# A change to a kernel

A Trainium2 kernel in raw Bass. Each change is traced through the code before it is run; then its result is given, and at the end why.

## The kernel

This version passes the check below. Parts that the changes do not touch are left out, as marked.

~~~python
import itertools
from contextlib import ExitStack
import concourse.bass as bass
from concourse import mybir
ALU = mybir.AluOpType
ACT = mybir.ActivationFunctionType
AX = mybir.AxisListType.X
F32 = mybir.dt.float32
F16 = mybir.dt.float16
BF16 = mybir.dt.bfloat16
I32 = mybir.dt.int32
U16 = mybir.dt.uint16
# ... lines 13 to 15 left out
E = 53125
D = 256
NP = 125
NT = N // NP
EC = E // NP
HEADS = 4
# ... lines 22 to 29 left out
PAIR = 256
PAIRS = (E + NT * (PAIR - 1)) // PAIR
COLS = 2 * PAIRS
GRP = 8
GROUPS = COLS // GRP
TILES_B = (E + NT * 127) // 128
GROUPS_B = (TILES_B + GRP - 1) // GRP
COLS_B = GROUPS_B * GRP
QUADS = GRP // 2
DEEP = 3
# ... lines 40 to 46 stand in the diff
RANK_PHASE = MARK_PHASES + TOTAL_PHASES
B_PHASE = 16
B_STEPS = 17
B_END = B_PHASE + 2 * B_STEPS
# ... lines 51 to 56 stand in the diff
AW = 260
U5 = 5
SPANS = ((0, 112), (112, NP))
# ... lines 60 to 63 left out
LOW = 2048
# ... lines 65 to 71 left out
MOE_TILES = (2 * N + EXP * 127) // 128
MOE_BODY = 14
# ... lines 74 to 83 left out
    def up(self):
        self.n += 1
        return 1
class Floor:
    def __init__(self, nc, at):
        self.nc, self.at = nc, at
    def tile(self, name, shape, dt=F32):
        size = 2 if dt in (F16, BF16, U16) else 4
        for n in shape[1:]:
            size *= n
        t = self.nc.alloc_sbuf_tensor_at(name, list(shape), dt, offset=self.at)
        self.at += (size + 31) // 32 * 32
        assert self.at <= 229344, (name, self.at)
        return t
def build(nc, x, src, dst, etype, W, a_l, a_r, wr, br, w1, b1, w2, b2,
          self_W, self_b, rel_W, router, mw1, mb1, mw2, mb2, out):
    ctx = ExitStack()
    sem = lambda name: ctx.enter_context(nc.semaphore(name))
    sems = lambda name, n: [sem(f"{name}_{k}") for k in range(n)]
    ps = ctx.enter_context(nc.psum_tensor("ps", [128, 8, 512], F32))
# ... lines 104 to 111 stand in the diff
    ident, ones, before, upto, lower, iota_n = (base.tile(n, [128, 128]) for n in ("ident", "ones", "before", "upto", "lower", "iota_n"))
    iota_c, iota_r = base.tile("iota_c", [128, COLS], F16), base.tile("iota_r", [128, 128], F16)
    zeros_e = base.tile("zeros_e", [128, NT * CHAINS + 1], F16)
    row_f = base.tile("row_f", [128, 1])
    xa = base.tile("xa", [NP, NT, D])
    acc = base.tile("acc", [NP, NT * AW])
    acc3 = acc[:, :].rearrange("p (t c) -> p t c", c=AW)
    gath = base.tile("gath", [128, RING, AW])
    hot_at = base.at
# ... lines 121 to 126 left out
    words = {"a": 1, "b": 2}
    unit, units, cols = {"a": PAIR, "b": 128}, {"a": PAIRS, "b": COLS_B}, {"a": COLS, "b": COLS_B}
    local = {g: base.tile(f"local_{g}", [128, cols[g]]) for g in "ab"}
    index = {g: base.tile(f"index_{g}", [128, cols[g]], I32) for g in "ab"}
    acc_at = {g: base.tile(f"acc_at_{g}", [1, units[g]], I32) for g in "ab"}
# ... lines 132 to 135 left out
    low = Floor(nc, base.at)
    keys = {g: low.tile(f"key_{g}", [NP, EC], I32) for g in "ab"}
# ... lines 138 to 147 left out
    plan = {g: low.tile(f"plan_{g}", [NP, 4, EC]) for g in "ab"}
    plans_at = low.at
    src_f, dst_f, typed_f, tmp_e = (low.tile(n, [NP, EC]) for n in ("src_f", "dst_f", "typed_f", "tmp_e"))
    tile_f, pos = ({g: low.tile(f"{n}_{g}", [NP, EC]) for g in "ab"} for n in ("tile_f", "pos"))
    local_f = low.tile("local_f", [NP, EC])
    key_f, oth_f = {"a": src_f, "b": dst_f}, {"a": dst_f, "b": typed_f}
    above_b, mark_b, unmark_b, ones_b = (low.tile(n, [128, 128], BF16) for n in ("above_b", "mark_b", "unmark_b", "ones_b"))
    early = {"a": Floor(nc, hot_at), "b": Floor(nc, h_at)}
    totals = {g: early[g].tile(f"totals_{g}", [1, NT, CHAINS]) for g in "ab"}
    prefix = {g: early[g].tile(f"prefix_{g}", [1, NT * CHAINS + 1]) for g in "ab"}
    bases = {g: early[g].tile(f"bases_{g}", [1, NT, CHAINS]) for g in "ab"}
    cnt, whole, shift = (low.tile(n, [1, NT]) for n in ("cnt", "whole", "shift"))
    ends = low.tile("ends", [1, 2, NT])
    end_col = low.tile("end_col", [NT, 2])
    reach = {g: early[g].tile(f"reach_{g}", [NT, units[g]]) for g in "ab"}
    plans_end = low.at
    unit_tile = low.tile("unit_tile", [1, COLS_B])
    assert early["a"].at <= hot_at + 4 * RING * NP and early["b"].at <= h_end
    in_tile = {g: m.bitcast(BF16)[:, 0:NT * EC].rearrange("p (q e) -> p q e", e=EC) for g, m in (
        ("a", acc[:, :]), ("b", xa[:, :, :].rearrange("p t d -> p (t d)")))}
# ... lines 168 to 175 stand in the diff
    hot_t = low.tile("hot_t", [NP, 2, GRP, 128], BF16)
    hle = low.tile("hle", [128, 2, GRP * HEADS])
    score = low.tile("score", [128, 2, 2, GRP * HEADS])
    expo = low.tile("expo", [128, 2, GRP * HEADS])
    mid = Floor(nc, base.at)
    wide = mid.tile("wide", [128, NT * D])
    self_s = mid.tile("self_s", [128, 2, D])
    sb_s = mid.tile("sb_s", [NP, D])
    moe_at = mid.at
# ... lines 185 to 187 left out
    mid.at = plans_at
# ... lines 189 to 199 left out
    br_s = mid.tile("br_s", [NP, 1])
    assert b1_s_at >= low.at
    junk_d = mid.tile("junk_d", [NP, D])
    digits = mid.tile("digits", [128, len(CHOICE)], I32)
    found, tried, digit = (mid.tile(n, [128, 1], I32) for n in ("found", "tried", "digit"))
    votes, chosen, positive, sign, wanted, limit = (mid.tile(n, [128, 1]) for n in ("votes", "chosen", "positive", "sign", "wanted", "limit"))
    over, level, run = (mid.tile(n, [NP, NT]) for n in ("over", "level", "run"))
    junk = hot[:, :, :].rearrange("p s n -> p (s n)").bitcast(BF16)[:, 0:N]
    dinv = mid.tile("dinv", [NP, NT, HEADS])
# ... lines 209 to 215 stand in the diff
    mw2_s = end.tile("mw2_s", [128, EXP * 2 * D])
    r_s = end.tile("r_s", [EXP, D])
# ... lines 218 to 232 left out
    at_w1, at_w2 = (end.tile(n, [1, MOE_TILES], I32) for n in ("at_w1", "at_w2"))
# ... lines 234 to 238 left out
    hot_er = gath[:, :, :].rearrange("p s c -> p (s c)")[0:NP, 0:NT * 128].bitcast(F16).rearrange("p (j r) -> p j r", r=128)
    hot_ec = wide[0:NP, 0:2 * NT * MOE_TILES].bitcast(F16).rearrange("p (k t v c) -> p k t v c", k=2, v=2, c=MOE_TILES)
    w1_flat = w1b[:, :, :].rearrange("p e n -> p (e n)")
# ... lines 242 to 248 stand in the diff
    rank_made, rank_read = sem("rank_made"), sem("rank_read")
    ends_turned, reach_ready, reach_summed = sem("ends_turned"), sem("reach_ready"), sem("reach_summed")
    planned, slots_ready, tail_spread = sem("sorts_planned"), sem("slots_ready"), sem("tail_spread")
    var_ready, root_done, norm_ready = sem("var_ready"), sem("root_done"), sem("norm_ready")
# ... lines 253 to 261 stand in the diff
    parts_ready, gm_ready = sem("hl_parts_ready"), sem("gm_ready")
    s_gath = sems("gathered", RING)
    hot_ready, hot_turned, hot_copied = sem("hot_ready"), sem("hot_turned"), sem("hot_copied")
    picked, pick_summed, scored, exp_done = sem("picked"), sem("pick_summed"), sem("scored"), sem("exp_done")
    rows_weighed = sem("rows_weighed")
    summed = {g: sem(f"pairs_summed_{g}") for g in "ab"}
    added = {g: sem(f"pairs_added_{g}") for g in "ab"}
    acc_normed, x1_made, x_added, dotted = sem("acc_normed"), sem("x1_made"), sem("x_added"), sem("dotted")
    wcol_ready, wcol_turned, wrow_ready, w_stored, wall_in = (
        sem(n) for n in ("wcol_ready", "wcol_turned", "wrow_ready", "w_stored", "wall_in"))
    up_made, gelu_done, down_made, ffn_copied, b2_added, x2_made = (
        sem(n) for n in ("up_made", "gelu_done", "down_made", "ffn_copied", "b2_added", "x2_made"))
    y_made, y_copied = sem("y_made"), sem("y_copied")
    rel_hot, self_made, self_added = sem("rel_hot"), sem("self_made"), sem("self_added")
    rs_turned, rt_copied = sem("rs_turned"), sem("rt_copied")
    third_summed, x3_made, router_centered = sem("third_summed"), sem("x3_made"), sem("router_centered")
    logit_made, logit_ready, prob_exp = (sem(n) for n in ("logit_made", "logit_ready", "prob_exp"))
    routed, route_made = sem("routed"), sem("route_made")
    er_col, er_row, er_hot, nodes_made = (sem(n) for n in ("er_col", "er_row", "er_hot", "nodes_made"))
    moe_ready = sem("moe_ready")
    turned, first_done, second_done, gelu_e, rows_in, staged, y_done = (
        sem(n) for n in ("turned", "first_done", "second_done", "gelu_e", "rows_in", "staged", "y_done"))
    y_put = sems("y_put", MOE_BODY)
    y_in, combined, out_stored = sems("y_in", SETS), sem("combined"), sem("out_stored")
    iota_p = ps[:, 3, 0:128]
# ... lines 287 to 307 left out
    def setup_pool(p):
        p.memset(ones[:, :], 1.0).then_inc(pool_step, pn.up())
        p.wait_ge(pool_step, pn.n)
        for tile, op, cm in ((ident, ALU.is_equal, -1), (before, ALU.is_gt, -1), (upto, ALU.is_ge, -1), (lower, ALU.is_gt, 1)):
            p.affine_select(tile[:, :], ones[:, :], pattern=[[-cm, 128]], compare_op=op, fill=0.0, base=0, channel_multiplier=cm)
        for tile, n in ((iota_c, COLS), (iota_r, 128), (iota_n, 128)):
            p.iota(tile[:, :], [[1, n]], base=0, channel_multiplier=0, allow_small_or_imprecise_dtypes=True)
        p.iota(row_f[:, :], [[1, 1]], base=0, channel_multiplier=1, allow_small_or_imprecise_dtypes=True)
        p.iota(away[:, :], [[1, 1]], base=0, channel_multiplier=AWAY, allow_small_or_imprecise_dtypes=True)
        p.memset(ones_b[:, :], 1.0)
        p.memset(prefix["a"][:, 0:1], 0.0)
# ... lines 319 to 324 stand in the diff
        s.dma_start(keys["b"][:, :], ev(dst)).then_inc(dst_in, 16)
        for lo, hi in SPANS:
            s.dma_start(xa[lo:hi, :, :], x_rows[lo:hi, :, :]).then_inc(x_in, 16)
        s.dma_start(type_i[:, :], ev(etype)).then_inc(typ_in, 16)
# ... lines 329 to 335 stand in the diff
            for k, a in ((0, a_r), (4, a_l)):
                s.dma_start(a_bd[(h % 2) * HD:(h % 2 + 1) * HD, h // 2, k + h:k + h + 1],
                            a[0, h, :].rearrange("(d o) -> d o", o=1)).then_inc(a_in, 16)
    plan_bank = lambda g, h: ps[:, {"a": 4, "b": 6}[g] + h, :]
    def marks_vector(v):
        v.wait_ge(pool_ready, CONSTS)
# ... lines 342 to 357 left out
    def chain_bases(v, g, n):
        v.wait_ge(totals_made, n + 1)
        for h, (lo, m) in enumerate(CHAIN_HALVES):
# ... lines 361 to 378 left out
        v.scalar_tensor_tensor(shift[:, :], shift[:, :], float(unit[g]), first[:, :, 0], ALU.mult, ALU.subtract).then_inc(vector_step, vn.up())
        v.wait_ge(vector_step, vn.n)
        v.tensor_tensor(bases[g][:, :, :], first, shift[:, :].unsqueeze(2).to_broadcast([1, NT, CHAINS]), ALU.add).then_inc(bases_ready, 1)
    def chain_totals(t, g, n, half):
        lo, m = CHAIN_HALVES[half]
# ... lines 384 to 389 left out
    def rank_step(t, g, n, i):
# ... lines 391 to 394 left out
        for h, (lo, m) in enumerate(CHAIN_HALVES):
# ... lines 396 to 401 left out
            t.matmul(bank, mark_b[0:NP, 0:NP], at(i), start=False, stop=(i == PSTEPS - 1), skip_group_check=True).then_inc(rank_made, 1)
    def read_rank(v, g, n, i):
        for h, (lo, m) in enumerate(CHAIN_HALVES):
# ... lines 405 to 407 left out
    def finish_places(v, g, n):
        v.wait_ge(rank_read, 2 * PSTEPS * (n + 1))
        row, column = plan[g][:, 0, :], plan[g][:, 1, :]
        v.tensor_scalar(column, pos[g][:, :], 1.0 / 128, -63.5 / 128, ALU.mult, ALU.add)
        v.scalar_tensor_tensor(local_f[:, :], tile_f[g][:, :], -float(NP), key_f[g][:, :], ALU.mult, ALU.add).then_inc(vector_step, vn.up())
        v.wait_ge(vector_step, vn.n)
        v.tensor_scalar(column, column, BIG, BIG, ALU.add, ALU.subtract).then_inc(vector_step, vn.up())
        v.wait_ge(vector_step, vn.n)
# ... lines 416 to 431 stand in the diff
        v.wait_ge(vector_step, vn.n)
        v.tensor_scalar(tmp_e[:, :], tmp_e[:, :], BIG, BIG, ALU.add, ALU.subtract).then_inc(vector_step, vn.up())
        v.wait_ge(vector_step, vn.n)
        v.scalar_tensor_tensor(pay2, tmp_e[:, :], -float(LOW), oth_f["b"][:, :], ALU.mult, ALU.add)
        v.tensor_scalar(local_f[:, :], local_f[:, :], 1.0, None, ALU.add).then_inc(vector_step, vn.up())
# ... lines 437 to 444 stand in the diff
        t.matmul(plan_bank(g, 0)[0:NT, 0:1], ends[:, n, :], ones[0:1, 0:1], start=True, stop=True).then_inc(ends_turned, 1)
    def unit_tiles_tensor(t, g, n):
        t.wait_ge(reach_ready, n + 1)
        t.matmul(plan_bank(g, 0)[0:1, 0:units[g]], ones[0:NT, 0:1], reach[g][:, :], start=True, stop=True).then_inc(reach_summed, 1)
    def reach_vector(v, g, n):
# ... lines 450 to 452 left out
        v.tensor_scalar(reach[g][:, :], iota_c[0:NT, 0:units[g]], -MARK / unit[g], end_col[:, n:n + 1], ALU.add, ALU.is_ge).then_inc(reach_ready, 1)
    def unit_tiles_vector(v, g, n):
        v.wait_ge(reach_summed, n + 1)
        tiles = unit_tile[:, 0:units[g]]
        v.tensor_scalar(tiles, plan_bank(g, 0)[0:1, 0:units[g]], float(NT - 1), None, ALU.min).then_inc(vector_step, vn.up())
# ... lines 458 to 460 left out
        v.tensor_scalar(acc_at[g][:, :], tiles, float(AW), None, ALU.mult).then_inc(vector_step, vn.up())
# ... lines 462 to 487 left out
    def h_steps_scalar(a):
        a.wait_ge(norm_ready, 1)
        for step in range(H_SLOTS):
            t = step
            if t < NT:
                if t >= U5:
                    a.wait_ge(x_turned, t - U5 + 1)
                a.activation(xs[:, t % U5, :], flat(xa, t), ACT.Identity, bias=nmr[:, t:t + 1], scale=rstd[:, t:t + 1]).then_inc(x_normed, 1)
# ... lines 496 to 502 left out
            if t >= 0:
# ... lines 504 to 507 left out
                if t == 0:
                    a.wait_ge(pool_ready, HRL)
                a.copy(hrl[0:NP, t, :], ps[0:NP, 2 + t % 2, D:264]).then_inc(h_copied, 1)
            yield
    def h_weights_tensor(t_eng):
        t_eng.wait_ge(pool_ready, CONSTS)
# ... lines 514 to 543 left out
            yield
    def h_sync(s):
        for t in range(NT):
# ... lines 547 to 598 stand in the diff
    def close_sort(t, g):
        for k in range(words[g]):
            ins = t.matmul(ps[:, 6 + k, 0:COLS], zeros_e[0:NP, 0:128], iota_c[0:NP, :], start=False, stop=True, skip_group_check=True)
        ins.then_inc(sort_closed, 1)
    def unpack_words(v):
        word, low_i = hi_s[:, :], local["a"][:, :].bitcast(I32)
        v.wait_ge(sort_closed, 1)
        v.wait_ge(words_back, 16)
        v.tensor_tensor(word, word, ps[:, 6, 0:COLS], ALU.add).then_inc(vector_step, vn.up())
        v.wait_ge(vector_step, vn.n)
        v.tensor_scalar(index["a"][:, :], word.bitcast(I32), 20, LOW, ALU.logical_shift_right, ALU.bitwise_and)
        v.tensor_scalar(low_i, word.bitcast(I32), 13, LOW - 1, ALU.logical_shift_right, ALU.bitwise_and).then_inc(vector_step, vn.up())
        v.wait_ge(vector_step, vn.n)
        v.tensor_tensor(index["a"][:, :], index["a"][:, :], low_i, ALU.bitwise_or).then_inc(slots_ready, 1)
        v.tensor_scalar(word.bitcast(I32), word.bitcast(I32), 24, 127, ALU.logical_shift_right, ALU.bitwise_and).then_inc(vector_step, vn.up())
        v.wait_ge(vector_step, vn.n)
        v.tensor_scalar(local["a"][:, :], word.bitcast(I32), -2.0, None, ALU.add).then_inc(vector_step, vn.up())
# ... lines 616 to 627 left out
    def sort_a_pool(p):
        p.wait_ge(words_ready, 1)
        p.wait_ge(slots_cleared, 64)
        for c in range(SENT):
            if c >= RING:
                p.wait_ge(s_gath[c % RING], 16 * (c // RING))
            p.indirect_dma_start(slot_tab, bass.IndirectOffsetOnAxis(ap=sent_to[:, c:c + 1], axis=0),
                                 sent_word[:, c:c + 1], None).then_inc(s_gath[c % RING], 16)
    def send_words(p, lo, hi):
        if lo == 0:
            p.wait_ge(words_ready, 2)
        for c in range(lo, hi):
            slot = c % RING
            p.wait_ge(s_gath[slot], 16 * (sent_by(slot) + groups_in(slot) + c // RING))
            p.indirect_dma_start(slot_tab_b, bass.IndirectOffsetOnAxis(ap=sent_to_b[:, c:c + 1], axis=0),
                                 sent_word_b[:, c:c + 1], None).then_inc(s_gath[slot], 16)
# ... lines 644 to 650 stand in the diff
        v.wait_ge(vector_step, vn.n)
        v.tensor_tensor(index["b"][:, :], index["b"][:, :], high_b[:, :], ALU.bitwise_or)
        v.tensor_scalar(hi_b[:, :], hi_b[:, :], 0, 127, ALU.logical_shift_right, ALU.bitwise_and).then_inc(vector_step, vn.up())
        v.wait_ge(vector_step, vn.n)
        v.tensor_scalar(high_b[:, :].bitcast(F32), hi_b[:, :], 0.0, None, ALU.add).then_inc(vector_step, vn.up())
# ... lines 656 to 662 stand in the diff
    def left_scores(v):
        parts = hl_parts[:, :].rearrange("p (t h c) -> p t h c", t=NT, h=HEADS)
# ... lines 665 to 676 left out
    def front_vector(v):
# ... lines 678 to 697 left out
        v.wait_ge(vector_step, vn.n)
        norm_sums(v, ALL)
# ... lines 700 to 707 stand in the diff
                unit_tiles_vector(v, "a", 0)
            if i == A_STEPS - 2:
                left_scores(v)
        unpack_words(v)
    def front_scalar(a):
        a.wait_ge(pool_ready, CONSTS)
        h_weights_scalar(a)
        norm_root(a, 1, ALL)
        a.wait_ge(planned, 1)
# ... lines 717 to 723 stand in the diff
        for half in range(2):
            chain_totals(t, "a", 0, half)
# ... lines 726 to 729 left out
        t.wait_ge(planned, 1)
        open_sort(t, "a")
# ... lines 732 to 738 stand in the diff
        close_sort(t, "a")
    def plan_b_vector(v, k):
        if k < MARK_PHASES:
            per = -(-NT // MARK_PHASES)
            if k == 0:
                v.wait_ge(typ_in, 16)
                v.tensor_copy(tmp_e[:, :], type_i[:, :]).then_inc(vector_step, vn.up())
                v.wait_ge(vector_step, vn.n)
                yield
                v.scalar_tensor_tensor(typed_f[:, :], tmp_e[:, :], float(N), src_f[:, :], ALU.mult, ALU.add)
                v.memset(prefix["b"][:, 0:1], 0.0)
                tile_numbers(v, "b")
                v.wait_ge(x_normed, NT)
                yield
            for q in range(k * per, min(NT, (k + 1) * per)):
                mark_tiles(v, "b", q, q + 1)
                yield
        elif k == RANK_PHASE:
            for _ in range(3):
                yield
            chain_bases(v, "b", 1)
# ... lines 760 to 771 left out
    def plan_b_tensor(t, k, late):
# ... lines 773 to 782 left out
        if k == B_PHASE and not late:
            t.wait_ge(planned, 2)
            open_sort(t, "b")
    def gather_group(p, k, table, width, g):
        per = GRP * 128 // unit[g]
        if k == TAIL:
            p.wait_ge(tail_spread, words[g])
# ... lines 790 to 797 left out
    def attention_pool(p):
        p.wait_ge(gm_ready, 1)
        p.partition_all_reduce(gmax[:, :], gm[:, :], 128, RMAX).then_inc(pool_ready, 1)
# ... lines 801 to 805 left out
    def spread_tail(v, g):
        at = slice(GRP * TAIL, cols[g])
        rows = {"a": hi_s.bitcast(I32), "b": high_b}[g][:, 0:cols[g] - GRP * TAIL]
        v.tensor_scalar(rows, local[g][:, at], 0.0, away[:, 0:1], ALU.is_lt, ALU.mult).then_inc(vector_step, vn.up())
        v.wait_ge(vector_step, vn.n)
        v.tensor_tensor(index[g][:, at], index[g][:, at], rows, ALU.add).then_inc(tail_spread, 1)
    def one_hots(v, k, g, ready):
        if k >= DEEP:
            v.wait_ge(summed[g], GRP * 128 // unit[g] * (k - DEEP + 1))
        at = local[g][:, k * GRP:(k + 1) * GRP]
        v.tensor_tensor(hot[:, ring(k):ring(k) + GRP, :], iota_p[:, 0:NP].unsqueeze(1).to_broadcast([128, GRP, NP]),
                        at.unsqueeze(2).to_broadcast([128, GRP, NP]), ALU.is_equal).then_inc(ready, 1)
# ... lines 818 to 821 left out
        at = acc[:, bass.ds(offset, width)]
# ... lines 823 to 832 left out
    def attention_vector(v):
        hr_max = gmax[:, :].unsqueeze(1).to_broadcast([128, GRP, HEADS])
        v.wait_ge(slots_ready, 1)
        v.wait_ge(pool_ready, GMAX)
        v.tensor_copy(iota_p, iota_n[:, :]).then_inc(vector_step, vn.up())
        v.wait_ge(vector_step, vn.n)
        for k in range(2):
            one_hots(v, k, "a", hot_ready)
        v.memset(acc[:, :], 0.0).then_inc(vector_step, vn.up())
# ... lines 842 to 848 stand in the diff
            v.wait_ge(pick_summed, k + 1)
            v.tensor_tensor(rows3(score[:, g, 1, :]), rows3(hle[:, g, :]), hr_max, ALU.add)
# ... lines 851 to 853 left out
            next(steps, None)
# ... lines 855 to 865 left out
            for half in range(2):
                rows = gath[:, lo + 4 * half:lo + 4 * half + 4, 0:D].rearrange("p s (h d) -> p s h d", h=HEADS)
                by = weight_p(g)[:, 4 * half:4 * half + 4, :]
                v.tensor_tensor(rows, rows, by.unsqueeze(3).to_broadcast([128, 4, HEADS, HD]), ALU.mult).then_inc(rows_weighed, 1)
# ... lines 870 to 889 left out
    def attention_scalar(a):
        for k in range(2):
            copy_hots(a, k)
        for k in range(GROUPS):
            lo = ring(k)
            a.wait_ge(scored, k + 1)
# ... lines 896 to 902 stand in the diff
    def turn_hots(t, k):
        t.wait_ge(hot_ready, k + 1)
# ... lines 905 to 910 left out
    def attention_tensor(t):
# ... lines 912 to 915 left out
        for k in range(-1, GROUPS):
# ... lines 917 to 930 left out
            for half in range(2):
# ... lines 932 to 934 left out
                if half == 0:
                    plan_b_tensor(t, k, 1)
# ... lines 937 to 943 stand in the diff
    def ffn_sync(s):
        bcast = lambda row, k: row.rearrange("(o d) -> o d", o=1).to_broadcast([k, row.shape[0]])
# ... lines 946 to 948 left out
        phase = iter(range(B_PHASE + 2, GROUPS, 2))
        beside = lambda: s.wait_ge(added["a"], QUADS * next(phase) + 2)
        for i in range(SETS):
            beside()
            for lo, hi in SPANS:
                s.dma_start(xa[lo:hi, set_of(i), :], x_rows[lo:hi, set_of(i), :]).then_inc(x_in, 16)
# ... lines 955 to 987 left out
    def choose_vector(v):
# ... lines 989 to 991 left out
        for r, (_, low_bit) in enumerate(CHOICE):
# ... lines 993 to 996 left out
        v.tensor_scalar(run[:, :], w_col[:, :], 0.0, None, ALU.is_ge, ALU.add, accum_out=votes[0:NP, :]).then_inc(wcol_ready, 1)
        v.wait_ge(wcol_turned, 1)
        v.tensor_scalar(positive[:, :], ps[:, 7, 0:1], TOPK - 0.5, None, ALU.is_ge).then_inc(vector_step, vn.up())
# ... lines 1000 to 1007 left out
        for r, (bits, low_bit) in enumerate(CHOICE):
            v.tensor_tensor(tried[:, :], digits[:, r:r + 1], found[:, :], ALU.bitwise_or).then_inc(vector_step, vn.up())
            step()
            v.tensor_scalar(junk, w_all[:, :], tried[:, :].bitcast(F32), None, ALU.is_ge, ALU.add, accum_out=votes[:, :]).then_inc(vector_step, vn.up())
            step()
            v.tensor_scalar(chosen[:, :], votes[:, :], wanted[:, 0:1], None, ALU.is_ge).then_inc(wcol_ready, 1)
            v.wait_ge(wcol_turned, 3 + r)
            v.tensor_scalar(digit[:, :], ps[:, 7, 256 + r:257 + r], -1.0, float(2 ** low_bit), ALU.add, ALU.mult).then_inc(vector_step, vn.up())
# ... lines 1016 to 1021 left out
        v.tensor_scalar(level[:, :], w_col[:, :], limit[0:NP, 0:1], None, ALU.is_equal).then_inc(vector_step, vn.up())
# ... lines 1023 to 1049 left out
    def ffn_vector(v):
# ... lines 1051 to 1056 left out
        def divide(i):
            rows = acc3[:, set_of(i), 0:D].rearrange("p t (h d) -> p t h d", h=HEADS)
            v.tensor_tensor(rows, rows, dinv[:, set_of(i), :].unsqueeze(3).to_broadcast([NP, U5, HEADS, HD]), ALU.mult).then_inc(acc_normed, 1)
# ... lines 1060 to 1124 left out
    def ffn_scalar(a):
# ... lines 1126 to 1130 left out
        for step in range(U5 + 2):
            t = step
            if t < U5:
                a.activation(acc_cols(t, D), flat(xa, t), ACT.Identity, bias=nmr[:, t:t + 1], scale=rstd[:, t:t + 1]).then_inc(x_normed, 1)
# ... lines 1135 to 1138 left out
        for i in range(SETS):
            for c in range(HC):
                for half, (lo, n) in enumerate(SPLIT):
                    m = 16 * i + 2 * c + half
                    a.wait_ge(up_made, m + 1)
                    a.activation(hid[:, c, lo:lo + n], ps[:, m % 4, 0:n], ACT.Gelu_apprx_tanh, bias=b1_s[:, c:c + 1]).then_inc(gelu_done, 1)
# ... lines 1145 to 1187 left out
                choose_tensor(t_eng, (i, "up", c))
# ... lines 1189 to 1211 left out
    def table_pool(p):
        p.wait_ge(norm_ready, 5)
        p.memset(acc[:, :], 0.0).then_inc(pool_ready, 1)
        p.memset(gath[:, :, D:AW], 1.0).then_inc(pool_ready, 1)
# ... lines 1216 to 1250 left out
    def table_sync(s):
        y_rows = y_tab.rearrange("(r n) d -> n r d", r=REL)
        for t in range(NT):
            s.wait_ge(y_copied, t + 1)
            for lo, hi in SPANS:
                s.dma_start(y_rows[t * NP + lo:t * NP + hi, :, :], ybuf[lo:hi, t % U5, :, :]).then_inc(rows_stored[t % U5], 16)
# ... lines 1257 to 1285 left out
    def relation_vector(v):
        v.wait_ge(slots_ready, 3)
        v.wait_ge(pool_ready, ONES1)
        v.wait_ge(rel_in, 16 * 6)
        v.wait_ge(y_copied, NT)
        v.tensor_copy(iota_p, iota_n[:, :]).then_inc(vector_step, vn.up())
# ... lines 1292 to 1304 left out
    def relation_scalar(a):
        a.wait_ge(norm_ready, 5)
        for i in range(NT):
            a.wait_ge(x_turned, TURN["self"] + i)
            a.activation(xs[:, 0, :], flat(xa, i), ACT.Identity, bias=nmr[:, i:i + 1], scale=rstd[:, i:i + 1]).then_inc(x_normed, 1)
# ... lines 1310 to 1316 left out
    def relation_tensor(t):
        t.wait_ge(pool_ready, ONES1)
# ... lines 1319 to 1345 left out
    def route_pool(p):
        p.iota(order[:, :, :], [[0, NT], [-1, EXP]], base=EXP, channel_multiplier=0, allow_small_or_imprecise_dtypes=True)
        p.iota(dump[:, :], [[128, MOE_TILES]], base=2 * (N + NP + 1), channel_multiplier=1, allow_small_or_imprecise_dtypes=True)
        p.iota(row_id[:, :], [[1, 1]], base=1, channel_multiplier=1, allow_small_or_imprecise_dtypes=True).then_inc(pool_ready, 1)
    def route_scalar(a):
# ... lines 1351 to 1358 left out
        for t in range(NT):
            a.activation(acc_cols(t, D), flat(xa, t), ACT.Identity, bias=nmr[:, t:t + 1], scale=rstd[:, t:t + 1]).then_inc(x_normed, 1)
        for k in range(2):
            a.wait_ge(er_col, k + 1)
            a.mul(hot_ec[:, k, :, 0, :], hot_ec[:, k, :, 1, :], row_id[:, 0:1]).then_inc(er_row, 1)
# ... lines 1364 to 1400 left out
    def route_sync(s):
        for t in range(NT):
            s.wait_ge(x_normed, TURN["moe"] + t + 1)
            for lo, hi in SPANS:
                s.dma_start(xn_tab[t * NP + lo:t * NP + hi, :], acc[lo:hi, t * AW:t * AW + D]).then_inc(rows_stored[t % U5], 16)
    def route_vector(v):
        v.wait_ge(added["b"], COLS_B)
# ... lines 1408 to 1426 left out
        v.wait_ge(pool_ready, IOTAS)
        v.wait_ge(logit_made, NT)
        for k, (left, most) in enumerate(((logit_p, s1), (comb[:, :, :], s2))):
# ... lines 1430 to 1433 left out
            v.tensor_tensor(top[:, :, :], left, b8(most), ALU.is_equal).then_inc(vector_step, vn.up())
# ... lines 1435 to 1439 left out
            v.tensor_tensor(top[:, :, :], top[:, :, :], b8(s2), ALU.is_equal).then_inc(vector_step, vn.up())
# ... lines 1441 to 1460 left out
        v.tensor_scalar(reach_e[:, :], iota_c[0:EXP, 0:MOE_TILES], tot_e[:, 2:3], None, ALU.is_ge).then_inc(routed, 1)
# ... lines 1462 to 1481 left out
        for k in range(2):
            v.tensor_tensor(hot_ec[:, k, :, 1, :], iota_r[0:NP, 0:MOE_TILES].unsqueeze(1).to_broadcast([NP, NT, MOE_TILES]),
                            spread(slot_col[:, k, :], MOE_TILES), ALU.is_equal).then_inc(er_col, 1)
# ... lines 1485 to 1491 left out
        v.tensor_scalar(tile_e[:, :], ps[0:1, 4, 0:MOE_TILES], float(EXP - 1), None, ALU.min).then_inc(vector_step, vn.up())
# ... lines 1493 to 1496 left out
        tiles, rows = ps[:, 6, MOE_TILES:2 * MOE_TILES], ps[:, 6, 0:MOE_TILES]
# ... lines 1498 to 1502 left out
        v.tensor_tensor(place_f[:, :], rows, held[:, :], ALU.mult).then_inc(vector_step, vn.up())
# ... lines 1504 to 1507 left out
        v.scalar_tensor_tensor(node_f[:, :], node_f[:, :], float(NP), place_f[:, :], ALU.mult, ALU.add).then_inc(vector_step, vn.up())
        v.wait_ge(vector_step, vn.n)
        v.tensor_scalar(away_e[:, :], node_f[:, :], 0.0, away[:, 0:1], ALU.is_equal, ALU.mult).then_inc(vector_step, vn.up())
# ... lines 1511 to 1602 left out
        at = {}
# ... lines 1604 to 1621 left out
    def moe_scalar(a):
        a.wait_ge(moe_ready, 1)
        a.wait_ge(moe_in, MOE_IN)
        for u in range(MOE_TILES):
# ... lines 1626 to 1630 left out
            for c in range(2):
                ins = a.activation(hid_e[:, u % 2, c, :], ps[:, 2 + u % 2, c * 128:(c + 1) * 128], ACT.Gelu,
                                   bias=w1_flat[:, bass.ds(b_at[u % MOE_BODY] + 3 * D + c, 1)])
# ... lines 1634 to 1670 left out
    with ctx, nc.Block() as block:
        @block.sync
        def _(s):
# ... lines 1674 to 1682 left out
        def _(p):
# ... lines 1684 to 1692 left out
        def _(v):
# ... lines 1694 to 1703 left out
        def _(a):
# ... lines 1705 to 1713 left out
        def _(t):
# ... lines 1715 to 1739 left out
~~~

## The check

Each version is built for the chip and then run in the instruction-level simulator with its race detector on. The run must end, and the outputs must be finite and agree with the reference within bounds. A version can fail by a data race, a semaphore race, a deadlock, NaN or inf, wrong values, a read of memory that it has not written, or a refusal by the build. The simulator fills memory that was never written with NaN and refuses most reads of bytes that still belong to an earlier tile. The race detector takes semaphore waits and drains, with what follows from them, as order. Queue order serves between TensorE's matmuls and transposes, except in the row-tile case below; on another engine it does not order a compute instruction's write after an earlier compute instruction's read, whatever the distance. It also counts as data races, when nothing orders them, two engines on one PSUM bank and 32-partition quadrant, reads included; two matmuls from different row tiles of one tiling mode into one bank and quadrant; and two Pool instructions in which different Q7 cores both read or both write the same 16 partitions, the cores being counted from each operand's start partition. A wait on an engine's compute instruction covers its earlier compute instructions. Most reads of SBUF or PSUM bytes last written under another tensor's name are refused, padding included.

## Change 1, to the kernel above

~~~diff
--- before.py
+++ after.py
@@ -40,7 +40,7 @@
 RING = DEEP * GRP
 SORT_N = 17
 SORT_STEPS = EC // SORT_N
-A_STEPS = 19
+A_STEPS = 18
 SENT = EC - A_STEPS * SORT_N
 MARK_PHASES = 3
 TOTAL_PHASES = 2
@@ -51,6 +51,7 @@
 SENT_B = EC - B_STEPS * SORT_N
 SEND_FIRST, SEND_NORMED, SEND_FFN = 16, 1, 3
 CHUNKS = ((0, 9), (9, 17))
+LIT = (4, 4)
 TAIL = E // 128 // GRP
 AWAY = 23
 LOAD = 4
@@ -104,8 +105,8 @@
     h_tab = nc.dram_tensor("h_tab", [N, AW], F32, kind="Internal").ap()
     y_tab = nc.dram_tensor("y_tab", [REL * N, D], F32, kind="Internal").ap()
     w_tab = nc.dram_tensor("w_tab", [N], F32, kind="Internal").ap()
-    slot_tab = nc.dram_tensor("slot_tab", [128 * COLS, 1], F32, kind="Internal").ap()
-    slot_tab_b = nc.dram_tensor("slot_tab_b", [128 * COLS_B, 1], I32, kind="Internal").ap()
+    slot_tab = nc.dram_tensor("slot_tab", [128 * (COLS + SENT), 1], F32, kind="Internal").ap()
+    slot_tab_b = nc.dram_tensor("slot_tab_b", [128 * (COLS_B + SENT_B), 1], I32, kind="Internal").ap()
     xn_tab = nc.dram_tensor("xn_tab", [N, D], F32, kind="Internal").ap()
     y_nodes = nc.dram_tensor("y_nodes", [2 * N + MOE_TILES * 128, D], F32, kind="Internal").ap()
     base = Floor(nc, 16512)
@@ -168,8 +169,9 @@
     hot_c = low.tile("hot_c", [NP, SORT_N, COLS], F16)
     hot_r = low.tile("hot_r", [NP, SORT_N, 128], F16)
     bits_a = low.tile("bits_a", [NP, EC], U16)
-    sent_word = low.tile("sent_word", [NP, SENT])
-    sent_to = low.tile("sent_to", [NP, SENT], I32)
+    sent_word = low.tile("sent_word", [128, SENT])
+    sent_to = low.tile("sent_to", [128, SENT], I32)
+    apart, turned_bits = hot_r, tmp_e
     hot_of = {"a": hot_c[:, :, :].rearrange("p s c -> p (s c)").bitcast(BF16).rearrange("p (s c) -> p s c", c=COLS), "b": hot_c[:, :, :]}
     hi_s = low.tile("hi_s", [128, COLS])
     pay = low.tile("pay", [NP, 2, SORT_N, 128], F16)
@@ -209,7 +211,8 @@
     xn_t = wide[:, 0:2 * N].rearrange("p (k n) -> p k n", k=2)
     xb = wide[0:NP, :].rearrange("p (t d) -> p t d", d=D)
     ybuf = Floor(nc, ybuf_at).tile("ybuf", [NP, U5, REL, D])
-    sent_word_b, sent_to_b = (mid.tile(n, [NP, SENT_B], I32) for n in ("sent_word_b", "sent_to_b"))
+    sent_word_b, sent_to_b = (mid.tile(n, [128, SENT_B], I32) for n in ("sent_word_b", "sent_to_b"))
+    assert mid.at - 4 * 2 * 128 >= low.at
     hi_b, high_b = (mid.tile(n, [128, COLS_B], I32) for n in ("hi_b", "high_b"))
     end = Floor(nc, moe_at)
     w1b = end.tile("w1b", [128, EXP, W1B])
@@ -242,7 +245,7 @@
     vector_step, scalar_step, pool_step = sem("vector_step"), sem("scalar_step"), sem("pool_step")
     vn, an, pn = Steps(), Steps(), Steps()
     pool_ready = sem("pool_ready")
-    CONSTS, ABD, HRL, GMAX, ACC1, ONES1, IOTAS = range(1, 8)
+    CONSTS, ABD, HRL, SENDS, GMAX, ACC1, ONES1, IOTAS = range(1, 9)
     src_in, dst_in, typ_in, w_in, a_in, x_in = (sem(n) for n in ("src_in", "dst_in", "typ_in", "w_in", "a_in", "x_in"))
     ffn_in, rel_in, moe_in = sem("ffn_in"), sem("rel_in"), sem("moe_in")
     tiles_marked, totals_made, bases_ready = sem("tiles_marked"), sem("totals_made"), sem("bases_ready")
@@ -253,9 +256,9 @@
     w_turned_p, w_turned_a, wa_made, wa_copied = (sem(n) for n in ("w_turned_p", "w_turned_a", "wa_made", "wa_copied"))
     x_normed, x_turned, xt_copied = sem("x_normed"), sem("x_turned"), sem("xt_copied")
     h_made, h_copied, rows_stored = sem("h_made"), sem("h_copied"), sems("rows_stored", U5)
-    rows_hot = {g: sem(f"rows_hot_{g}") for g in "ab"}
+    rows_hot, rows_lit = sem("rows_hot"), sem("rows_lit")
     cols_hot = {g: sem(f"cols_hot_{g}") for g in "ab"}
-    weighed = {g: sem(f"payloads_weighed_{g}") for g in "ab"}
+    weighed = sem("payloads_weighed")
     moved = {g: sem(f"columns_moved_{g}") for g in "ab"}
     sort_closed = sem("sort_closed")
     slots_cleared, words_ready, words_back = (sem(n) for n in ("slots_cleared", "words_ready", "words_back"))
@@ -319,6 +322,10 @@
         p.memset(zeros_e[:, :], 0.0).then_inc(pool_ready, 1)
         p.memset(a_bd[:, :, :], 0.0).then_inc(pool_ready, 1)
         p.memset(hrl[:, :, :], -3.0e38).then_inc(pool_ready, 1)
+        for word, to, columns, n in ((sent_word, sent_to, COLS, SENT), (sent_word_b, sent_to_b, COLS_B, SENT_B)):
+            p.memset(word[:, :], 0)
+            ins = p.iota(to[:, :], [[128, n]], base=128 * columns, channel_multiplier=1)
+        ins.then_inc(pool_ready, 1)
     def setup_sync(s):
         ev = lambda v: v.rearrange("(p c) -> p c", c=EC)
         s.dma_start(keys["a"][:, :], ev(src)).then_inc(src_in, 16)
@@ -329,7 +336,7 @@
         s.dma_start(w_cat[:, :, 0:D], matrix(W)).then_inc(w_in, 16)
         s.wait_ge(pool_ready, ABD)
         for table, n, dt in ((slot_tab, COLS, F32), (slot_tab_b, COLS_B, I32)):
-            slots = table.rearrange("(p c) o -> p (c o)", c=n)
+            slots = table[0:128 * n, :].rearrange("(p c) o -> p (c o)", c=n)
             for half in range(2):
                 s.dma_start(slots[:, half * (n // 2):(half + 1) * (n // 2)], zeros_e[:, 0:n].bitcast(dt)).then_inc(slots_cleared, 16)
         for h in range(HEADS):
@@ -416,16 +423,22 @@
         v.scalar_tensor_tensor(row, column, -128.0, pos[g][:, :], ALU.mult, ALU.add).then_inc(vector_step, vn.up())
     def finish_words(v):
         low_bits, high_bits = plan["a"][:, 2, :], plan["a"][:, 3, :]
-        v.tensor_scalar(high_bits.bitcast(I32), local_f[:, :], 2.0 * 2 ** 23, 4.0 * 2 ** 23, ALU.mult, ALU.add)
-        v.tensor_scalar(tmp_e[:, :], oth_f["a"][:, :], float(LOW), 15.0 * LOW, ALU.is_ge, ALU.mult).then_inc(vector_step, vn.up())
-        v.wait_ge(vector_step, vn.n)
-        v.scalar_tensor_tensor(bits_a[:, :], oth_f["a"][:, :], 15.0 * 1024, tmp_e[:, :], ALU.add, ALU.add).then_inc(vector_step, vn.up())
-        v.wait_ge(vector_step, vn.n)
-        v.tensor_copy(low_bits, bits_a[:, :].bitcast(F16)).then_inc(planned, 1)
-        v.wait_ge(planned, 1)
-        v.tensor_tensor(sent_word[:, :], low_bits[:, EC - SENT:], high_bits[:, EC - SENT:], ALU.mult)
-        v.scalar_tensor_tensor(sent_to[:, :], plan["a"][:, 0, EC - SENT:], float(COLS), plan["a"][:, 1, EC - SENT:], ALU.mult, ALU.add
+        v.tensor_scalar(tmp_e[:, :], oth_f["a"][:, :], float(LOW), None, ALU.is_ge)
+        v.tensor_scalar(local_f[:, :], local_f[:, :], 2.0, 4.0, ALU.mult, ALU.add).then_inc(vector_step, vn.up())
+        v.wait_ge(vector_step, vn.n)
+        v.scalar_tensor_tensor(bits_a[:, :], tmp_e[:, :], -float(LOW), oth_f["a"][:, :], ALU.mult, ALU.add)
+        v.scalar_tensor_tensor(tmp_e[:, :], tmp_e[:, :], -256.0, local_f[:, :], ALU.mult, ALU.add).then_inc(vector_step, vn.up())
+        v.wait_ge(vector_step, vn.n)
+        v.tensor_scalar(high_bits.bitcast(I32), tmp_e[:, :], 2.0 ** 23, None, ALU.mult)
+        v.tensor_scalar(bits_a[:, :], bits_a[:, :], 15.0 * 1024, None, ALU.add).then_inc(vector_step, vn.up())
+        v.wait_ge(vector_step, vn.n)
+        v.tensor_copy(low_bits, bits_a[:, :].bitcast(F16)).then_inc(vector_step, vn.up())
+        v.wait_ge(pool_ready, SENDS)
+        v.wait_ge(vector_step, vn.n)
+        v.tensor_tensor(sent_word[0:NP, :], low_bits[:, EC - SENT:], high_bits[:, EC - SENT:], ALU.mult)
+        v.scalar_tensor_tensor(sent_to[0:NP, :], plan["a"][:, 0, EC - SENT:], float(COLS), plan["a"][:, 1, EC - SENT:], ALU.mult, ALU.add
                                ).then_inc(words_ready, 1)
+        v.tensor_scalar(turned_bits[:, :], low_bits, -1.0, None, ALU.mult).then_inc(planned, 1)
     def finish_pays(v):
         pay1, pay2 = plan["b"][:, 2, :], plan["b"][:, 3, :]
         v.tensor_scalar(tmp_e[:, :], oth_f["b"][:, :], 1.0 / LOW, -(LOW - 1) / 2 / LOW, ALU.mult, ALU.add).then_inc(vector_step, vn.up())
@@ -437,8 +450,8 @@
         v.wait_ge(vector_step, vn.n)
         v.scalar_tensor_tensor(pay1, tmp_e[:, :], 128.0, local_f[:, :], ALU.mult, ALU.add).then_inc(planned, 1)
     def finish_sent(v):
-        v.scalar_tensor_tensor(sent_word_b[:, :], oth_f["b"][:, EC - SENT_B:], 128.0, local_f[:, EC - SENT_B:], ALU.mult, ALU.add)
-        v.scalar_tensor_tensor(sent_to_b[:, :], plan["b"][:, 0, EC - SENT_B:], float(COLS_B), plan["b"][:, 1, EC - SENT_B:], ALU.mult, ALU.add
+        v.scalar_tensor_tensor(sent_word_b[0:NP, :], oth_f["b"][:, EC - SENT_B:], 128.0, local_f[:, EC - SENT_B:], ALU.mult, ALU.add)
+        v.scalar_tensor_tensor(sent_to_b[0:NP, :], plan["b"][:, 0, EC - SENT_B:], float(COLS_B), plan["b"][:, 1, EC - SENT_B:], ALU.mult, ALU.add
                                ).then_inc(words_ready, 1)
     def turn_ends(t, g, n):
         t.wait_ge(rank_read, 2 * PSTEPS * (n + 1))
@@ -547,52 +560,74 @@
             s.wait_ge(h_copied, t + 1)
             for lo, hi in SPANS:
                 s.dma_start(h_tab[t * NP + lo:t * NP + hi, :], hbuf[lo:hi, t % U5, :]).then_inc(rows_stored[t % U5], 16)
-    def rows_hot_step(v, g, i, c):
+    def lit(c):
+        return range(CHUNKS[c][1] - LIT[c], CHUNKS[c][1])
+    def edges_vector(v, i, c):
+        if i:
+            v.wait_ge(moved["a"], 2 * (i - 1) + c + 1)
+        for j in range(*CHUNKS[c]):
+            at = i * SORT_N + j
+            if j not in lit(c):
+                v.tensor_scalar(pay[:, 0, j, :], iota_r[0:NP, :], plan["a"][:, 0, at:at + 1], plan["a"][:, 2, at:at + 1],
+                                ALU.is_equal, ALU.mult)
+            v.tensor_scalar(hot_of["a"][:, j, :], iota_c[0:NP, :], plan["a"][:, 1, at:at + 1], plan["a"][:, 3, at:at + 1],
+                            ALU.is_equal, ALU.mult).then_inc(cols_hot["a"], 1)
+    def edges_scalar(a, i, c):
+        for j in lit(c):
+            at = i * SORT_N + j
+            ins = a.activation(apart[:, j, :], iota_r[0:NP, :], ACT.Abs, bias=plan["a"][:, 0, at:at + 1], scale=-1.0)
+        ins.then_inc(scalar_step, an.up())
+        if i:
+            a.wait_ge(moved["a"], 2 * (i - 1) + c + 1)
+        a.wait_ge(scalar_step, an.n)
+        for j in lit(c):
+            at = i * SORT_N + j
+            a.activation(pay[:, 0, j, :], apart[:, j, :], ACT.Relu, bias=plan["a"][:, 2, at:at + 1],
+                         scale=turned_bits[:, at:at + 1]).then_inc(rows_lit, 1)
+    def edges_tensor(t, i, c):
+        lo, hi = CHUNKS[c]
+        for j in range(lo, hi):
+            t.wait_ge(cols_hot["a"], i * SORT_N + j + 1)
+            if j in lit(c):
+                t.wait_ge(rows_lit, i * sum(LIT) + c * LIT[0] + j - lit(c)[0] + 1)
+            ins = t.matmul(ps[:, 6, 0:COLS], pay[:, 0, j, :], hot_of["a"][:, j, :], start=False, stop=False, skip_group_check=True)
+        ins.then_inc(moved["a"], 1)
+    def rows_hot_step(v, i, c):
         lo, hi = CHUNKS[c]
         n = hi - lo
         if i:
-            v.wait_ge(weighed[g], 2 * (i - 1) + c + 1)
+            v.wait_ge(weighed, 2 * (i - 1) + c + 1)
         at = i * SORT_N + lo
-        numbers = iota_r[0:NP, :] if g == "a" else iota_p[0:NP, :]
-        v.tensor_tensor(hot_r[:, lo:hi, :], numbers.unsqueeze(1).to_broadcast([NP, n, 128]),
-                        plan[g][:, 0, at:at + n].unsqueeze(2).to_broadcast([NP, n, 128]), ALU.is_equal).then_inc(rows_hot[g], 1)
-    def col_hot_step(v, g, i, c, j):
+        v.tensor_tensor(hot_r[:, lo:hi, :], iota_p[0:NP, :].unsqueeze(1).to_broadcast([NP, n, 128]),
+                        plan["b"][:, 0, at:at + n].unsqueeze(2).to_broadcast([NP, n, 128]), ALU.is_equal).then_inc(rows_hot, 1)
+    def hot_steps(v, i, c):
         lo, hi = CHUNKS[c]
-        if j == lo and i:
-            v.wait_ge(moved[g], 2 * (i - 1) + c + 1)
-        at = i * SORT_N + j
-        if g == "a":
-            ins = v.tensor_scalar(hot_of[g][:, j, 0:cols[g]], iota_c[0:NP, 0:cols[g]], plan[g][:, 1, at:at + 1], plan[g][:, 3, at:at + 1],
-                                  ALU.is_equal, ALU.mult)
-        else:
-            ins = v.tensor_scalar(hot_of[g][:, j, 0:cols[g]], iota_c[0:NP, 0:cols[g]], plan[g][:, 1, at:at + 1], None, ALU.is_equal)
-        if g == "a" or j == hi - 1:
-            ins.then_inc(cols_hot[g], 1)
-    def hot_steps(v, g, i, c):
-        rows_hot_step(v, g, i, c)
+        rows_hot_step(v, i, c)
         yield
-        for j in range(*CHUNKS[c]):
-            col_hot_step(v, g, i, c, j)
+        for j in range(lo, hi):
+            if j == lo and i:
+                v.wait_ge(moved["b"], 2 * (i - 1) + c + 1)
+            at = i * SORT_N + j
+            ins = v.tensor_scalar(hot_of["b"][:, j, 0:COLS_B], iota_c[0:NP, 0:COLS_B], plan["b"][:, 1, at:at + 1], None, ALU.is_equal)
+            if j == hi - 1:
+                ins.then_inc(cols_hot["b"], 1)
             yield
-    def weigh_step(a, g, i, c):
-        a.wait_ge(rows_hot[g], 2 * i + c + 1)
+    def weigh_step(a, i, c):
+        a.wait_ge(rows_hot, 2 * i + c + 1)
         if i:
-            a.wait_ge(moved[g], 2 * (i - 1) + c + 1)
+            a.wait_ge(moved["b"], 2 * (i - 1) + c + 1)
         for j in range(*CHUNKS[c]):
             at = i * SORT_N + j
-            for k in range(words[g]):
-                ins = a.mul(pay[:, k, j, :], hot_r[:, j, :], plan[g][:, 2 + k, at:at + 1])
-        ins.then_inc(weighed[g], 1)
-    def move_step(t, g, i, c):
-        if g == "b":
-            t.wait_ge(cols_hot[g], 2 * i + c + 1)
-        t.wait_ge(weighed[g], 2 * i + c + 1)
+            for k in range(words["b"]):
+                ins = a.mul(pay[:, k, j, :], hot_r[:, j, :], plan["b"][:, 2 + k, at:at + 1])
+        ins.then_inc(weighed, 1)
+    def move_step(t, i, c):
+        t.wait_ge(cols_hot["b"], 2 * i + c + 1)
+        t.wait_ge(weighed, 2 * i + c + 1)
         for j in range(*CHUNKS[c]):
-            if g == "a":
-                t.wait_ge(cols_hot[g], i * SORT_N + j + 1)
-            for k in range(words[g]):
-                ins = t.matmul(ps[:, 6 + k, 0:cols[g]], pay[:, k, j, :], hot_of[g][:, j, 0:cols[g]], start=False, stop=False, skip_group_check=True)
-        ins.then_inc(moved[g], 1)
+            for k in range(words["b"]):
+                ins = t.matmul(ps[:, 6 + k, 0:COLS_B], pay[:, k, j, :], hot_of["b"][:, j, 0:COLS_B], start=False, stop=False, skip_group_check=True)
+        ins.then_inc(moved["b"], 1)
     def open_sort(t, g):
         for k in range(words[g]):
             t.matmul(ps[:, 6 + k, 0:COLS], zeros_e[0:NP, 0:128], iota_c[0:NP, :], start=True, stop=False, skip_group_check=True)
@@ -644,7 +679,7 @@
     def words_b_sync(s):
         for u in range(RING):
             s.wait_ge(s_gath[u], 16 * (sent_by(u) + groups_in(u) + sent_b_by(u)))
-        s.dma_start(hi_b[:, :], slot_tab_b.rearrange("(p c) o -> p (c o)", c=COLS_B)).then_inc(words_back, 16)
+        s.dma_start(hi_b[:, :], slot_tab_b[0:128 * COLS_B, :].rearrange("(p c) o -> p (c o)", c=COLS_B)).then_inc(words_back, 16)
     def merge_words(v):
         v.wait_ge(words_back, 32)
         v.tensor_scalar(high_b[:, :], hi_b[:, :], 7, 2 ** 14 - 1, ALU.logical_shift_right, ALU.bitwise_and).then_inc(vector_step, vn.up())
@@ -656,7 +691,7 @@
         v.wait_ge(vector_step, vn.n)
         v.tensor_tensor(local["b"][:, :], local["b"][:, :], high_b[:, :].bitcast(F32), ALU.add).then_inc(slots_ready, 1)
     def words_sync(s):
-        rows = slot_tab.rearrange("(p c) o -> p (c o)", c=COLS)
+        rows = slot_tab[0:128 * COLS, :].rearrange("(p c) o -> p (c o)", c=COLS)
         for u in range(RING):
             s.wait_ge(s_gath[u], 16 * sent_by(u))
         s.dma_start(hi_s[:, :], rows).then_inc(words_back, 16)
@@ -700,8 +735,7 @@
         norm_scale(v, 1, ALL)
         for i in range(A_STEPS):
             for c in range(2):
-                for _ in hot_steps(v, "a", i, c):
-                    pass
+                edges_vector(v, i, c)
             if i == 0:
                 reach_vector(v, "a", 0)
             if i == 1:
@@ -717,7 +751,7 @@
         steps = h_steps_scalar(a)
         for i in range(A_STEPS):
             for c in range(2):
-                weigh_step(a, "a", i, c)
+                edges_scalar(a, i, c)
                 next(steps, None)
     def front_tensor(t):
         t.wait_ge(pool_ready, CONSTS)
@@ -732,7 +766,7 @@
         steps = h_steps_tensor(t)
         for i in range(A_STEPS):
             for c in range(2):
-                move_step(t, "a", i, c)
+                edges_tensor(t, i, c)
                 next(steps, None)
             if i == 0:
                 unit_tiles_tensor(t, "a", 0)
@@ -842,7 +876,7 @@
         for k in range(GROUPS):
             g, lo = k % 2, ring(k)
             moving = k - B_PHASE
-            steps = plan_b_vector(v, k) if moving < 0 else hot_steps(v, "b", moving // 2, moving % 2) if k < B_END else iter(())
+            steps = plan_b_vector(v, k) if moving < 0 else hot_steps(v, moving // 2, moving % 2) if k < B_END else iter(())
             v.wait_ge(picked, k + 1)
             v.tensor_reduce(hle[:, g, :], ps[:, 2, 0:GRP * 12].rearrange("p (s c) -> p s c", c=3), AX, ALU.add).then_inc(pick_summed, 1)
             next(steps, None)
@@ -896,7 +930,7 @@
             a.activation(gath[:, lo:lo + GRP, D:AW], rows3(expo[:, k % 2, :]), ACT.Exp)
             a.activation(weight_p(k % 2), rows3(expo[:, k % 2, :]), ACT.Exp).then_inc(exp_done, 1)
             if B_PHASE <= k < B_END:
-                weigh_step(a, "b", (k - B_PHASE) // 2, (k - B_PHASE) % 2)
+                weigh_step(a, (k - B_PHASE) // 2, (k - B_PHASE) % 2)
             if k + 2 < GROUPS:
                 a.wait_ge(picked, k + 1)
                 copy_hots(a, k + 2)
@@ -937,7 +971,7 @@
                     if k + 2 < GROUPS:
                         turn_hots(t, k + 2)
             if B_PHASE <= k < B_END:
-                move_step(t, "b", (k - B_PHASE) // 2, (k - B_PHASE) % 2)
+                move_step(t, (k - B_PHASE) // 2, (k - B_PHASE) % 2)
             if k == B_END - 1:
                 close_sort(t, "b")
     FFN_IN = 16 * 12
~~~

### Trace

1. Hunks in order.
 - A_STEPS goes 19 to 18, so SENT = 425 - 306 = 119 (was 102). LIT = (4, 4) is new.
 - slot_tab and slot_tab_b gain SENT and SENT_B columns of 128 rows. sent_word and sent_to grow to 128 partitions, and so do the _b pair. apart aliases hot_r and turned_bits aliases tmp_e.
 - pool_ready gains the level SENDS = 4. rows_hot and weighed become single semaphores and rows_lit is new.
 - setup_pool fills the sent tiles, and the DRAM views are sliced.
 - finish_words is rewritten over tmp_e, local_f, bits_a, plan a and sent_*. finish_sent writes rows 0:NP.
 - edges_vector, edges_scalar and edges_tensor replace the sort steps of "a" (pay, hot_of a, apart, bank 6). The "b" steps are specialised, and the callers are renamed.

2. Counts. `CONSTS, ABD, HRL, SENDS, GMAX` are 1 to 5. setup_pool increments on zeros_e, a_bd, hrl, then the last iota: 1, 2, 3, 4. partition_all_reduce makes 5 = GMAX. The later names shift with it.

3. DRAM range. The iota for the "a" table gives 128*COLS + p + 128k with k up to 118. The greatest value is 128*COLS + 127 + 15104 = 128*(COLS+119) - 1, the last row of the grown table. For "b", k reaches 135 and the last row is hit the same way. Rows 125 to 127 therefore send zero to private padding rows. Within one DMA, the three padding targets differ by p. The readback takes only the first 128*COLS rows, so the unwritten padding is not read.

4. Who writes the sent tiles? Pool writes all 128 rows and Vector then writes 0:NP. Vector has `v.wait_ge(pool_ready, SENDS)` before the "a" write, and the "b" write comes later in the same program, so both are ordered. The "b" tiles sit in mid, and the new `assert mid.at - 4*2*128 >= low.at` guards them. The pair takes 2*544 = 1088 bytes while the assert subtracts 1024, so it permits a 64-byte overlap with the end of low. None exists here: the printed `assert b1_s_at >= low.at` holds lower in `mid`, which only grows from there (`junk_d`, `digits`, `dinv`) before the pair is placed.

5. Encoding. Is the new word equal to the old one? For oth = 100, local = 3: tmp = 0, local_f = 10, bits_a = 15460 (fp16 in [1,2)), and high_bits has exponent 10. For oth = 2050: tmp = 1, bits_a = 2 and then 15362, and tmp_e = 10 - 256 = -246. Then -246*2^23 = 10*2^23 - 2^31, which is sign set with exponent 10. The product has sign 1, exponent 10, mantissa 2 in its top ten bits. unpack_words takes 2048 from bit 31, 2 from bits 13 to 23, and 5 - 2 = 3 from bit 24 upward. Values agree, and the low factor is now always positive in [1,4).

6. Does Relu give the one-hot row? apart = |row - r|, and the result is Relu(low - low*|row - r|). It is low at distance 0, 0 at distance 1, and clamped to 0 beyond. This needs low > 0, which step 5 gives. ScalarE takes a [P,1] scale and bias per the Trainium skill's "ScalarE: Activation LUTs".

7. Order inside finish_words, instruction by instruction on Vector.
 - V1: `v.tensor_scalar(tmp_e[:, :], oth_f["a"][:, :], float(LOW), None, ALU.is_ge)`.
 - V2: local_f in place, increments vector_step. Then a wait, covering V1 and V2.
 - V3: `v.scalar_tensor_tensor(bits_a[:, :], tmp_e[:, :], -float(LOW), ...)`: reads tmp_e, no increment.
 - V4: `v.scalar_tensor_tensor(tmp_e[:, :], tmp_e[:, :], -256.0, local_f[:, :], ...)`: reads and writes tmp_e, increments.
 - Then the wait.
 Does anything order V4's write after V3's read of the same 125 x 425 fp32 elements? The wait before V3 was met by V2, so it covers nothing of V3. The wait after V4 comes too late. There is no drain between them. Both are on the Vector queue, where the check does not let queue order serve for a write after an earlier read. This is an unordered pair, on every schedule.

8. Is that pair avoidable by different bytes? tmp_e is one low tile, [NP, EC], and both instructions take `tmp_e[:, :]` whole. Replaced code had no such pair: it wrote tmp_e, waited, read it into bits_a, waited. The surviving code separates similar pairs too: in merge_words the OR reads high_b, and the rewrite of high_b follows a `v.wait_ge(vector_step, vn.n)`.

9. Rest of finish_words. V5 reads tmp_e into high_bits, and V6 updates bits_a in place; the wait after V4 covers V3's write of bits_a. The copy to low_bits follows a wait, and turned_bits overwrites tmp_e after a wait covering V5. planned is incremented by the last instruction, and its wait covers earlier Vector work. No second fault here.

10. apart reuse on ScalarE: step (i,0)'s Abs overwrites entries 5 to 8, which Relu of (i-1,0) read. Between them, step (i-1,1) executed `a.wait_ge(scalar_step, an.n)` on its own Abs, issued after that Relu, so the earlier Relu is covered. Step (i,1)'s Abs at 13 to 16 comes after the wait on Abs of (i,0), which covers Relu (i-1,1). Closed on first, middle and last trips.

11. Semaphore values in the sort: rows_lit gets 4 per chunk. TensorE at (0,0), j=5 waits 1, and j=8 waits 4. At (0,1), j=13 waits 0+4+0+1 = 5. At (9,0), j=5 waits 73; at (17,1), j=16 waits 136+4+3+1 = 144 = 18*8. cols_hot ends at 17*17+16+1 = 306 = 18*17. A cols_hot wait also covers the Vector pay write just before it. Both writers wait for moved 2(i-1)+c+1 before touching pay again.

12. Could the new waits lock? For i = 0 neither writer waits on moved. For i = 1, c = 0 both need moved 1, which needs only chunk (0,0). Relu follows its own Abs. No cycle appears in the printed lines; h_steps are partly omitted.

13. Aliases leaving the front: hot_r is rewritten by the "b" rows, and tmp_e by plan_b_vector at k = 0. Both follow unpack_words and its `v.wait_ge(sort_closed, 1)`, raised after the matmuls that needed every Relu. Ordered.

14. Weighing. The values, counts and aliases hold as printed. The certain fault is V3 against V4 on tmp_e in finish_words, reached in the front phase before any sorting; the loose 64 bytes of step 4 are only slack in the assert. The forecast is a data race report on tmp_e, a write unordered with the preceding Vector read.

Verdict before the run: it fails with a data race (chance of passing: 12 in 100).

### Result

The version passed the check. It also gave the right result on a Trainium2 chip.

## Why change 1 passed

A near version produced NaN or inf:

~~~text
NonfiniteError: dt.float16@hot_r_122_set:[[2176, 125], [1, 464]]_scaled_and_biased has 2128 nonfinite elements, 3.6689655172413795%
~~~

From that version to this one (the hunks that bear on the fault; 2 others are left out):

~~~diff
--- before.py
+++ after.py
@@ -172,6 +172,5 @@
     sent_word = low.tile("sent_word", [128, SENT])
     sent_to = low.tile("sent_to", [128, SENT], I32)
-    apart = hot_r[:, :, :].rearrange("p s c -> p (s c)")[:, 0:LIT[0] * COLS].rearrange("p (s c) -> p s c", c=COLS)
-    turned_bits = tmp_e
+    apart, turned_bits = hot_r, tmp_e
     hot_of = {"a": hot_c[:, :, :].rearrange("p s c -> p (s c)").bitcast(BF16).rearrange("p (s c) -> p s c", c=COLS), "b": hot_c[:, :, :]}
     hi_s = low.tile("hi_s", [128, COLS])
@@ -425,16 +424,20 @@
     def finish_words(v):
         low_bits, high_bits = plan["a"][:, 2, :], plan["a"][:, 3, :]
-        v.tensor_scalar(high_bits.bitcast(I32), local_f[:, :], 2.0 * 2 ** 23, 4.0 * 2 ** 23, ALU.mult, ALU.add)
-        v.tensor_scalar(tmp_e[:, :], oth_f["a"][:, :], float(LOW), 15.0 * LOW, ALU.is_ge, ALU.mult).then_inc(vector_step, vn.up())
-        v.wait_ge(vector_step, vn.n)
-        v.scalar_tensor_tensor(bits_a[:, :], oth_f["a"][:, :], 15.0 * 1024, tmp_e[:, :], ALU.add, ALU.add).then_inc(vector_step, vn.up())
-        v.wait_ge(vector_step, vn.n)
-        v.tensor_scalar(turned_bits[:, :], high_bits, -1.0, None, ALU.mult)
-        v.tensor_copy(low_bits, bits_a[:, :].bitcast(F16)).then_inc(planned, 1)
+        v.tensor_scalar(tmp_e[:, :], oth_f["a"][:, :], float(LOW), None, ALU.is_ge)
+        v.tensor_scalar(local_f[:, :], local_f[:, :], 2.0, 4.0, ALU.mult, ALU.add).then_inc(vector_step, vn.up())
+        v.wait_ge(vector_step, vn.n)
+        v.scalar_tensor_tensor(bits_a[:, :], tmp_e[:, :], -float(LOW), oth_f["a"][:, :], ALU.mult, ALU.add)
+        v.scalar_tensor_tensor(tmp_e[:, :], tmp_e[:, :], -256.0, local_f[:, :], ALU.mult, ALU.add).then_inc(vector_step, vn.up())
+        v.wait_ge(vector_step, vn.n)
+        v.tensor_scalar(high_bits.bitcast(I32), tmp_e[:, :], 2.0 ** 23, None, ALU.mult)
+        v.tensor_scalar(bits_a[:, :], bits_a[:, :], 15.0 * 1024, None, ALU.add).then_inc(vector_step, vn.up())
+        v.wait_ge(vector_step, vn.n)
+        v.tensor_copy(low_bits, bits_a[:, :].bitcast(F16)).then_inc(vector_step, vn.up())
         v.wait_ge(pool_ready, SENDS)
-        v.wait_ge(planned, 1)
+        v.wait_ge(vector_step, vn.n)
         v.tensor_tensor(sent_word[0:NP, :], low_bits[:, EC - SENT:], high_bits[:, EC - SENT:], ALU.mult)
         v.scalar_tensor_tensor(sent_to[0:NP, :], plan["a"][:, 0, EC - SENT:], float(COLS), plan["a"][:, 1, EC - SENT:], ALU.mult, ALU.add
                                ).then_inc(words_ready, 1)
+        v.tensor_scalar(turned_bits[:, :], low_bits, -1.0, None, ALU.mult).then_inc(planned, 1)
     def finish_pays(v):
         pay1, pay2 = plan["b"][:, 2, :], plan["b"][:, 3, :]
@@ -560,40 +563,32 @@
     def lit(c):
         return range(CHUNKS[c][1] - LIT[c], CHUNKS[c][1])
-    def own(c):
-        return CHUNKS[c][1] - CHUNKS[c][0] - LIT[c] + 1
     def edges_vector(v, i, c):
-        lo, hi = CHUNKS[c]
         if i:
             v.wait_ge(moved["a"], 2 * (i - 1) + c + 1)
-        for j in range(lo, hi):
+        for j in range(*CHUNKS[c]):
             at = i * SORT_N + j
-            ins = v.tensor_scalar(pay[:, 0, j, :], iota_r[0:NP, :], plan["a"][:, 0, at:at + 1], plan["a"][:, 2, at:at + 1],
-                                  ALU.is_equal, ALU.mult)
             if j not in lit(c):
-                v.tensor_scalar(hot_of["a"][:, j, :], iota_c[0:NP, :], plan["a"][:, 1, at:at + 1], plan["a"][:, 3, at:at + 1],
-                                ALU.is_equal, ALU.mult).then_inc(cols_hot["a"], 1)
-        ins.then_inc(cols_hot["a"], 1)
+                v.tensor_scalar(pay[:, 0, j, :], iota_r[0:NP, :], plan["a"][:, 0, at:at + 1], plan["a"][:, 2, at:at + 1],
+                                ALU.is_equal, ALU.mult)
+            v.tensor_scalar(hot_of["a"][:, j, :], iota_c[0:NP, :], plan["a"][:, 1, at:at + 1], plan["a"][:, 3, at:at + 1],
+                            ALU.is_equal, ALU.mult).then_inc(cols_hot["a"], 1)
     def edges_scalar(a, i, c):
+        for j in lit(c):
+            at = i * SORT_N + j
+            ins = a.activation(apart[:, j, :], iota_r[0:NP, :], ACT.Abs, bias=plan["a"][:, 0, at:at + 1], scale=-1.0)
+        ins.then_inc(scalar_step, an.up())
         if i:
             a.wait_ge(moved["a"], 2 * (i - 1) + c + 1)
-        for n, j in enumerate(lit(c)):
+        a.wait_ge(scalar_step, an.n)
+        for j in lit(c):
             at = i * SORT_N + j
-            ins = a.activation(apart[:, n, :], iota_c[0:NP, :], ACT.Abs, bias=plan["a"][:, 1, at:at + 1], scale=-1.0)
-        ins.then_inc(scalar_step, an.up())
-        a.wait_ge(scalar_step, an.n)
-        for n, j in enumerate(lit(c)):
-            at = i * SORT_N + j
-            ins = a.activation(hot_of["a"][:, j, :], apart[:, n, :], ACT.Relu, bias=plan["a"][:, 3, at:at + 1],
-                               scale=turned_bits[:, at:at + 1]).then_inc(cols_lit, 1)
+            a.activation(pay[:, 0, j, :], apart[:, j, :], ACT.Relu, bias=plan["a"][:, 2, at:at + 1],
+                         scale=turned_bits[:, at:at + 1]).then_inc(rows_lit, 1)
     def edges_tensor(t, i, c):
         lo, hi = CHUNKS[c]
-        ahead = i * (own(0) + own(1)) + c * own(0)
-        lit_ahead = i * sum(LIT) + c * LIT[0]
         for j in range(lo, hi):
+            t.wait_ge(cols_hot["a"], i * SORT_N + j + 1)
             if j in lit(c):
-                t.wait_ge(cols_hot["a"], ahead + own(c))
-                t.wait_ge(cols_lit, lit_ahead + j - lit(c)[0] + 1)
-            else:
-                t.wait_ge(cols_hot["a"], ahead + j - lo + 1)
+                t.wait_ge(rows_lit, i * sum(LIT) + c * LIT[0] + j - lit(c)[0] + 1)
             ins = t.matmul(ps[:, 6, 0:COLS], pay[:, 0, j, :], hot_of["a"][:, j, :], start=False, stop=False, skip_group_check=True)
         ins.then_inc(moved["a"], 1)
~~~

The fragile place is the ScalarE one-hot, Relu(w - w\*distance), whose intermediate must stay finite.

In the near version w was `plan["a"][:, 3]`, the number built from exponent bits. With local up to 124 the exponent field is 4 + 2\*124 = 252, so w reaches 2^125. The message's width of 464 is COLS, so the distance can reach 463. A product of 2^125 with a distance of 8 or more already exceeds fp32. Relu would turn -inf into 0, but the simulator stops at the scaled and biased value. The 2128 of 125 \* 464 = 58000 elements (3.67%) fit the few largest exponents.

The passing version uses Relu on the row side: `bias=plan["a"][:, 2, at:at + 1]`, `scale=turned_bits[:, at:at + 1]`. There w is the fp16 payload in [1, 4), since its bits run from 15360 to 17407, and the distance is at most 127. The intermediate therefore stays above about -504.

Relu also needs w positive, so `tmp_e` times -256 moves the sign into the high factor. The high factor stays on Vector, in `ALU.is_equal, ALU.mult`. The final product stays below 2^127. These bounds come from the code; that the simulator refuses the intermediate comes from the message.

The trace in hindsight. Step 7 went wrong. It took `v.scalar_tensor_tensor(tmp_e[:, :], tmp_e[:, :], -256.0, ...)` after the read of `tmp_e` into `bits_a` as a certain race. The pair is there and no wait separates it, but the run reported nothing. That does not mean that queue order serves a write after a read on Vector, and the printed code alone does not show why nothing was reported. The skill's Vector page documents stale read-after-write. The chip gave the right result, which is one observation and no guarantee.

Step 6 closed Relu on sign and distance alone and never bounded the intermediate. Multiplying the largest factor by the largest distance would have shown why the row side was chosen.

Step 4's 64 bytes are slack in the assert (1088 against 1024), and no overlap showed in the run.

To carry over. When a one-hot is made as Relu(w - w\*distance), bound w times the greatest distance as well as the sign of w, because the simulator refuses a nonfinite intermediate even where Relu would clamp it.
